# A change to a kernel

A Trainium2 kernel in raw Bass. Each change is traced through the code before it is run; then its result is given, and at the end why.

## The inputs

From the reference program:

~~~python
kernel_name = 'mk_gps_d2_gnn_r8_3b41a7'
~~~

The reference program's inputs, by name, type and shape:

~~~text
x: float32 [1250, 512]
src: int32 [20000]
dst: int32 [20000]
L0_gnn_W_self: float32 [512, 512]
L0_gnn_W_neigh: float32 [512, 512]
L0_gnn_bias: float32 [512]
L0_gnn_gamma: float32 [512]
L0_gnn_beta: float32 [512]
L0_mix_W_v: float32 [512, 512]
L0_mix_W_theta: float32 [512, 512]
L0_ffn_Wq: float32 [512, 1024]
L0_ffn_bq: float32 [1024]
L0_ffn_keys: float32 [8, 2, 256, 64]
L0_ffn_w_down: float32 [65536, 512]
L0_ffn_w_up: float32 [65536, 512]
L1_gnn_W_qkv: float32 [1536, 512]
L1_gnn_b_qkv: float32 [1536]
L1_gnn_W_ff: float32 [512, 512]
L1_gnn_b_ff: float32 [512]
L1_mix_w_qkv: float32 [1536, 512]
L1_mix_w_out: float32 [512, 512]
L1_mix_b_out: float32 [512]
L1_ffn_gw1: float32 [512, 256]
L1_ffn_gb1: float32 [256]
L1_ffn_gw2: float32 [256, 8]
L1_ffn_gb2: float32 [8]
L1_ffn_we1: float32 [8, 512, 1024]
L1_ffn_be1: float32 [8, 1024]
L1_ffn_we2: float32 [8, 1024, 512]
L1_ffn_be2: float32 [8, 512]
~~~

## The kernel

This version passes the check below. Parts that the changes do not touch are left out, as marked.

~~~python
from contextlib import ExitStack
import concourse.bass as bass
from concourse import mybir
F32 = mybir.dt.float32
F32R = mybir.dt.float32r
BF16 = mybir.dt.bfloat16
F16 = mybir.dt.float16
I32 = mybir.dt.int32
U32 = mybir.dt.uint32
U16 = mybir.dt.uint16
ALU = mybir.AluOpType
ACT = mybir.ActivationFunctionType
AX = mybir.AxisListType.X
P = 128
N = 1250
NT = -(-N // P)
NP = NT * P
TAIL = N - (NT - 1) * P
D = 512
KC = D // P
# ... lines 21 to 24 left out
HEADS = 8
NKEYS = 256
TOPK = 8
EXP = 8
HID = 1024
HC = HID // P
SPLIT = 4
# ... lines 32 to 34 left out
class Core:
    def __init__(self, nc, ctx, ins, out):
        self.nc, self.ctx, self.ins, self.out = nc, ctx, ins, out
        self.x = ctx.enter_context(nc.sbuf_tensor("x_rows", [P, NT, D], F32))
        self.xnT = ctx.enter_context(nc.sbuf_tensor("xnT", [P, KC, NP], F32))
        self.ident = ctx.enter_context(nc.sbuf_tensor("ident", [P, P], F32))
        self.shares = nc.dram_tensor("edge_shares", (NT, P, NT, P), F32, kind="Internal").ap()
# ... lines 42 to 47 stand in the diff
        self.live = []
        self.stage, self.passed = 0, None
    def sem(self, name):
        self.live.append(self.nc.alloc_semaphore(name=name))
        return self.live[-1]
    def end_stage(self):
        self.nc.clear_and_free_semaphores(self.live)
        self.live, self.passed = [], None
        self.nc.all_engine_barrier()
class RowStats:
    def __init__(self, c, st, tag):
        sb = lambda n, s: st.enter_context(c.nc.sbuf_tensor(tag + n, s, F32))
        self.c, self.stats, self.mv, self.rstd = c, sb("stats", [P, NT, 6]), sb("mv", [P, NT, 2]), sb("rstd", [P, NT])
        self.root = sb("root", [P, NT])
        self.s_mv, self.s_root = c.sem(tag + "moments"), c.sem(tag + "root")
    def moments(self, dve, part):
        lo, hi = ((0, SPLIT), (SPLIT, NT))[part]
        for t in range(lo, hi):
            dve.bn_stats(self.stats[:, t, :], self.c.x[:, t, :])
        dve.drain()
        for t in range(lo, hi):
            dve.bn_aggr(self.mv[:, t, :], self.stats[:, t, :])
        dve.drain()
        dve.tensor_scalar(self.rstd[:, lo:hi], self.mv[:, lo:hi, 1], EPS, None, ALU.add).then_inc(self.s_mv, 1)
        dve.wait_ge(self.s_root, part + 1)
        dve.reciprocal(self.rstd[:, lo:hi], self.root[:, lo:hi])
        dve.drain()
    def roots(self, act):
        for part, (lo, hi) in enumerate(((0, SPLIT), (SPLIT, NT))):
            act.wait_ge(self.s_mv, part + 1)
            act.activation(self.root[:, lo:hi], self.rstd[:, lo:hi], ACT.Sqrt).then_inc(self.s_root, 1)
    def normalise(self, dve, t, dst):
        one = bass.ds(t, 1)
        return dve.tensor_scalar(dst, self.c.x[:, one, :], self.mv[:, one, 0], self.rstd[:, one], ALU.subtract, ALU.mult)
# ... lines 82 to 89 left out
def stage_prepare(c, keep, ahead):
    nc, ins = c.nc, c.ins
    neigh, kv = keep
    ws, keys, bias, gamma = ahead
    with ExitStack() as st:
        sb = lambda n, s, d=F32: st.enter_context(nc.sbuf_tensor(n, s, d))
# ... lines 96 to 105 left out
        row = sb("row", [1, 6, NT * NG], F16)
# ... lines 107 to 109 left out
        node_i, node_id = sb("node_i", [P, NP], I32), sb("node_id", [P, NP], F16)
        zero = sb("zero", [P, D], BF16)
        hot_dst, hot_src = sb("hot_dst", [EC, 2, 4, P], BF16), sb("hot_src", [EC, 2, 4, NP], BF16)
        cnt16, mask, share, shareT = sb("cnt16", [P, 2, NP], U16), sb("mask", [P, 2, NP], BF16), sb("share", [P, NP]), sb("shareT", [P, NT, P])
        deg, rdeg, unlinked = sb("deg", [P, 2]), sb("rdeg", [P, 2]), sb("unlinked", [P, 1])
        psB, psT = ps("psB", [P, 6, D]), ps("psT", [P, 2, D])
        names = ("tail", "x0", "x", "edges_in", "w", "ahead", "id0", "id", "ones", "zero", "const", "edge_f", "ends", "edge_tr",
                 "edges", "bounds", "rows", "tr", "tdone", "gram", "gout", "flip", "flipped", "bar", "sum", "mm", "ev", "mean", "near", "nout",
# ... lines 118 to 124 left out
        def _(sp):
            sp.dma_start(edge_i[:, 0, :], ins["src"].rearrange("(g e) -> g e", g=NG)).then_inc(s["edges_in"], 16)
            sp.dma_start(edge_i[:, 1, :], ins["dst"].rearrange("(g e) -> g e", g=NG)).then_inc(s["edges_in"], 16)
            for name, lo, hi in (("x0", 0, SPLIT), ("x", SPLIT, NT - 1)):
                sp.dma_start(c.x[:, lo:hi, :], ins["x"][lo * P:hi * P, :].rearrange("(t p) d -> p t d", p=P)).then_inc(s[name], 16)
            sp.wait_ge(s["tail"], 1)
            sp.dma_start(c.x[0:TAIL, NT - 1, :], ins["x"][(NT - 1) * P:N, :]).then_inc(s["x"], 16)
            for w, name in ((wv, "W_vT"), (wth, "W_thetaT"), (wn, "W_neighT")):
                sp.dma_start(w[:, :, :], ins[name].rearrange("(k p) n -> p k n", p=P)).then_inc(s["w"], 16)
            sp.dma_start(beta[:, :], ins["beta"].partition_broadcast(P)).then_inc(s["w"], 16)
            sp.dma_start(ws[:, :, :], ins["W_selfT"].rearrange("(k p) n -> p k n", p=P)).then_inc(s["ahead"], 16)
            for dst, name in ((bias, "bias"), (gamma, "gamma")):
# ... lines 137 to 142 stand in the diff
                    sp.wait_ge(s["cnt_out"], j * 2 + (b + 1))
                    sp.dma_start(c.counts[bass.ds(t, 1), :, :].rearrange("a p n -> p (a n)"), cnt16[:, b, :]).then_inc(s[f"stored{b}"], 16)
                    sp.wait_ge(s["masked"], j * 2 + (b + 1))
                    sp.dma_start(c.masks[bass.ds(t, 1), :, :].rearrange("a p n -> p (a n)"), mask[:, b, :]).then_inc(s[f"stored{b}"], 16)
                    wait_alone(c, sp, s["turned_out"], j * 6 + (3 * b + 3))
                    sp.dma_start(c.shares[bass.ds(t, 1), :, :, :].rearrange("u p a n -> p (u a) n"), shareT[:, :, :]).then_inc(s["kept"], 16)
# ... lines 149 to 155 stand in the diff
            pool.wait_ge(s["tail"], 1)
            pool.memset(c.ident[:, :], 0.0).then_inc(s["id0"], 1)
            pool.wait_ge(s["id0"], 1)
            pool.affine_select(out=c.ident[:, :], in_=c.ident[:, :], compare_op=ALU.not_equal, fill=1.0,
                               base=0, pattern=[[-1, P]], channel_multiplier=1).then_inc(s["id"], 1)
            pool.memset(ones[:, :], 1.0).then_inc(s["ones"], 1)
            pool.memset(zero[:, :], 0.0).then_inc(s["zero"], 1)
            pool.iota(group_i[:, :], pattern=[[1, NG]], base=0, channel_multiplier=0).then_inc(s["const"], 1)
            pool.iota(tile_i[:, :], pattern=[[P, NT]], base=0, channel_multiplier=0).then_inc(s["const"], 1)
            pool.iota(node_i[:, :], pattern=[[1, NP]], base=0, channel_multiplier=0).then_inc(s["const"], 1)
# ... lines 166 to 171 left out
        def _(dve):
# ... lines 173 to 178 left out
            dve.memset(edges[:, :, NG:2 * NG], -2.0 * NP)
# ... lines 180 to 187 left out
            norm.moments(dve, 0)
# ... lines 189 to 191 left out
            norm.moments(dve, 1)
# ... lines 193 to 197 left out
            dve.tensor_scalar(tile_hi[:, :], tile_lo[:, :], float(P - 1), None, ALU.add)
# ... lines 199 to 202 left out
            dve.tensor_tensor(r[2], r[0], r[1], ALU.mult)
            dve.drain()
            dve.scalar_tensor_tensor(out=r[0], in0=r[2], scalar=-1000.0, in1=gid, op0=ALU.mult, op1=ALU.add)
            dve.scalar_tensor_tensor(out=r[1], in0=gid, scalar=1.0, in1=r[2], op0=ALU.add, op1=ALU.mult)
# ... lines 207 to 210 left out
            dve.tensor_scalar(bounds_f[:, 2, :], bounds_f[:, 0, :], 0.0, 1000.0, ALU.is_lt, ALU.mult)
            dve.drain()
            dve.tensor_tensor(bounds_f[:, 0, :], bounds_f[:, 0, :], bounds_f[:, 2, :], ALU.add)
# ... lines 214 to 216 left out
            dve.tensor_scalar(many_u[:, :], bounds_f[:, 3, :], 1.0, 1.0, ALU.max, ALU.add)
# ... lines 218 to 220 left out
            dve.wait_ge(s["tdone"], NT)
            dve.tensor_reduce(xsum[:, :], c.xnT[:, :, :], AX, ALU.add)
            dve.wait_ge(s["ones"], 1)
            dve.drain()
            for k in range(KC):
                bar = dve.tensor_scalar(xbar[:, k, :], ones[:, :], xsum[:, k:k + 1], 1.0 / N, ALU.mult, ALU.mult)
# ... lines 227 to 229 left out
            dve.tensor_tensor(beta[:, :], beta[:, :], psT[:, 1, :], ALU.add).then_inc(s["mean"], 1)
            dve.drain()
            dve.tensor_tensor(c.x[:, :, :], c.x[:, :, :], beta[:, :].unsqueeze(1).to_broadcast([P, NT, D]), ALU.add)
# ... lines 233 to 236 left out
            def one_hots(t, b):
# ... lines 238 to 243 left out
                with dve.Fori(0, many) as i:
                    for j in range(4):
                        at = bass.ds(first + i * 2 + j // 2, 1)
                        dve.wait_ge(s[f"hot_free{b}"], (before + i) * 4 + (j + 1))
                        dve.tensor_scalar(hot_dst[:, b, j, :], node_id[0:EC, 0:P], shifted[:, j % 2, at], None, ALU.is_equal)
                        dve.tensor_scalar(hot_src[:, b, j, :], node_id[0:EC, :], edges[:, j % 2, at], None,
# ... lines 250 to 265 left out
        def _(act):
            norm.roots(act)
            with act.Fori(0, NT // 2) as j:
                for b in range(2):
                    wait_alone(c, act, s["tr"], j * 2 + (b + 1))
                    act.activation(c.xnT[:, :, column(j * 2 + b)], psT[:, b, :].rearrange("p (k n) -> p k n", k=KC),
                                   ACT.Copy).then_inc(s["tdone"], 1)
# ... lines 273 to 278 left out
            for i in range(2 * KC):
                act.wait_ge(s["mm"], i + 1)
                dst, m, scale = (m1, KC - 1 - i, 1.0) if i < KC else (kv, i - KC, 1.0 / (N * D ** 0.5))
                act.activation(dst[:, m, :], psB[:, 4 + i % 2, :], ACT.Copy, scale=scale).then_inc(s["ev"], 1)
# ... lines 283 to 290 left out
            def counts(t, b):
# ... lines 292 to 295 left out
                act.activation(cnt16[:, b, :], C2[b][:, 0:NP], ACT.Copy, accum_out=deg[:, b:b + 1]).then_inc(s["cnt_out"], 1)
                act.activation(mask[:, b, :], C2[b][:, 0:NP], ACT.Relu, bias=unlinked[:, :], scale=NEG).then_inc(s["masked"], 1)
            def shares(t, b):
# ... lines 299 to 301 left out
                act.activation(share[:, :], cnt16[:, b, :], ACT.Copy, scale=rdeg[:, b:b + 1]).then_inc(s["share"], 1)
# ... lines 303 to 318 left out
        def _(pe):
            pe.wait_ge(s["id"], 1)
            pe.wait_ge(s["edge_f"], 1)
            for a in range(4):
                pe.transpose(psT[0:EC, 0, a * NG:(a + 1) * NG], edge_f[:, a // 2, a % 2 * EC:(a % 2 + 1) * EC],
                             c.ident[0:NG, 0:NG])
            pe.wait_ge(s["ends"], 1)
            for a in range(2):
                mm = pe.matmul(psT[0:1, 1, a * NG:(a + 1) * NG], ends[:, a:a + 1], c.ident[0:NG, 0:NG], start=True, stop=True)
# ... lines 328 to 330 left out
            def tile(t, b, first):
                pe.wait_ge(s["rows"], t + 1)
                if not first:
                    pe.wait_ge(s["tdone"], t - 1)
                for k in range(KC):
                    mm = pe.transpose(psT[:, b, k * P:(k + 1) * P], rows[:, b, k * P:(k + 1) * P], c.ident[:, :])
# ... lines 337 to 347 left out
            pe.wait_ge(s["tdone"], NT)
            pe.wait_ge(s["gout"], KC)
            for n in (3, 2, 1):
                for m in range(n):
                    mm = pe.transpose(FLIP[n][:, m * P:(m + 1) * P], gram[:, m, n * P:(n + 1) * P], c.ident[:, :])
# ... lines 353 to 396 left out
            def turn(t):
                pe.wait_ge(s["share"], t + 1)
                for g in range(3):
                    pe.wait_ge(s["turned_out"], t * 3 + (g - 1) if g else t * 3)
                    for a in range(4 * g, min(4 * g + 4, NT)):
                        mm = pe.transpose(psT[:, g % 2, a % 4 * P:(a % 4 + 1) * P], share[:, a * P:(a + 1) * P], c.ident[:, :])
# ... lines 403 to 409 left out
            turn(NT - 2)
            turn(NT - 1)
            pe.wait_ge(s["masked"], NT)
            for t in range(NT):
                if t >= 2:
                    pe.wait_ge(s["nout"], t - 1)
# ... lines 416 to 422 stand in the diff
    nc, ins = c.nc, c.ins
    neigh, kv = keep
    ws, keys, bias, gamma = ahead
# ... lines 426 to 432 stand in the diff
        stats1, mv1, rstd1, root1 = sb("stats1", [P, 6]), sb("mv1", [P, 2]), sb("rstd1", [P, 1]), sb("root1", [P, 1])
# ... lines 434 to 440 stand in the diff
        pick, chosen = sb("pick", [P, 4, TOPK, TOPK]), sb("chosen", [P, 4, TOPK])
# ... lines 442 to 462 stand in the diff
            pool.iota(number_i[:, :], pattern=[[1, TOPK]], base=0, channel_multiplier=0).then_inc(s["number0"], 1)
            pool.wait_ge(s["number0"], 1)
            pool.tensor_copy(number[:, :], number_i[:, :]).then_inc(s["number"], 1)
            for t in range(NT):
                for h in range(HEADS):
                    if h % 2 == 0:
                        pool.wait_ge(s["found"], t * STEPS + h // 2 + 1)
                    for k in range(TOPK):
                        nth = (t * HEADS + h) * TOPK + k
# ... lines 472 to 478 stand in the diff
            for b in range(2):
                for i in range(2):
                    dve.max(top[:, i, b, :], psS[:, i, NKEYS * b:NKEYS * (b + 1)])
            dve.drain()
            for b in range(2):
                for i in range(2):
                    find = dve.max_index(top_at[:, i, b, :], top[:, i, b, :], psS[:, i, NKEYS * b:NKEYS * (b + 1)])
            find.then_inc(s["scored"], 1)
        def choose(dve, q):
            h = q % STEPS * 2
            dve.tensor_tensor(pairs[:, :, :, :], top[:, 0, :, :].unsqueeze(3).to_broadcast([P, 2, TOPK, TOPK]),
                              top[:, 1, :, :].unsqueeze(2).to_broadcast([P, 2, TOPK, TOPK]), ALU.add)
# ... lines 491 to 495 left out
            dve.tensor_scalar(lowest[:, h:h + 2], best[:, h:h + 2, 0], -1.0, None, ALU.mult).then_inc(s["best"], 1)
# ... lines 497 to 500 left out
            dve.tensor_scalar(side[:, 1, :, :], best_at[:, :, :], TOPK - 1, None, ALU.bitwise_and)
            dve.drain()
            dve.tensor_tensor(pick[:, :, :, :].rearrange("p a k n -> p (a k) n"),
                              side[:, :, :, :].rearrange("p i b k -> p (i b k)").unsqueeze(2).to_broadcast([P, 4 * TOPK, TOPK]),
                              number[:, :].unsqueeze(1).to_broadcast([P, 4 * TOPK, TOPK]), ALU.is_equal)
            dve.drain()
            dve.tensor_tensor(pick[:, :, :, :], pick[:, :, :, :],
                              top_at[:, :, :, :].rearrange("p i b n -> p (i b) n").unsqueeze(2).to_broadcast([P, 4, TOPK, TOPK]),
                              ALU.mult)
            dve.drain()
            dve.tensor_reduce(chosen[:, :, :], pick[:, :, :, :], AX, ALU.add)
            dve.drain()
            dve.scalar_tensor_tensor(out=rows_at[:, h:h + 2, :], in0=chosen[:, 0:2, :], scalar=float(NKEYS), in1=chosen[:, 2:4, :],
                                     op0=ALU.mult, op1=ALU.add).then_inc(s["found"], 1)
        def shares_of(dve, q):
            h = q % STEPS * 2
            dve.wait_ge(s["soft"], 2 * q + 2)
            dve.reciprocal(rtotal[:, :], total[:, h:h + 2])
            dve.drain()
            dve.tensor_tensor(part[:, :, :], expo[:, h:h + 2, :], rtotal[:, :].unsqueeze(2).to_broadcast([P, 2, TOPK]), ALU.mult)
        def use(dve, t, h):
            b = h % 2
            for k in range(TOPK):
# ... lines 524 to 531 stand in the diff
        def layer_sum(dve, u):
            dve.wait_ge(s["layer"], u + 1)
            dve.tensor_tensor(h_sum[:, :], psH[:, 1, :], bias[:, :], ALU.add)
            dve.drain()
            dve.bn_stats(stats[:, :], h_sum[:, :])
            dve.drain()
            dve.bn_aggr(mv[:, :], stats[:, :])
            dve.drain()
            dve.tensor_scalar(rstd[:, :], mv[:, 1:2], EPS, None, ALU.add).then_inc(s["moments"], 1)
        def layer_norm(dve, u):
            dve.scalar_tensor_tensor(out=product[:, :], in0=h_sum[:, :], scalar=mv[:, 0:1], in1=gamma[:, :],
                                     op0=ALU.subtract, op1=ALU.mult)
            dve.tensor_tensor(c.x[:, u, :], c.x[:, u, :], psH[:, 0, :], ALU.add).then_inc(s["x1"], 1)
            dve.wait_ge(s["root"], u + 1)
            dve.reciprocal(rstd[:, :], root[:, :])
            dve.drain()
            dve.scalar_tensor_tensor(out=c.x[:, u, :], in0=product[:, :], scalar=rstd[:, 0:1], in1=c.x[:, u, :],
                                     op0=ALU.mult, op1=ALU.add)
# ... lines 550 to 554 left out
            dve.tensor_scalar(rstd1[:, :], mv1[:, 1:2], EPS, None, ALU.add).then_inc(s["moments1"], 1)
        def next_rows(dve, u):
            dve.wait_ge(s["root1"], u + 1)
            dve.reciprocal(rstd1[:, :], root1[:, :])
            dve.drain()
            dve.tensor_scalar(coming[:, u % 2, :], c.x[:, u, :], mv1[:, 0:1], rstd1[:, 0:1],
                              ALU.subtract, ALU.mult).then_inc(s["coming"], 1)
        @block.vector
        def _(dve):
# ... lines 564 to 566 left out
            dve.wait_ge(s["number"], 1)
# ... lines 568 to 594 left out
        def _(act):
# ... lines 596 to 606 left out
            def layer_root(u):
                act.wait_ge(s["moments"], u + 1)
                act.activation(root[:, :], rstd[:, :], ACT.Sqrt).then_inc(s["root"], 1)
            def x1_root(u):
                act.wait_ge(s["moments1"], u + 1)
                act.activation(root1[:, :], rstd1[:, :], ACT.Sqrt).then_inc(s["root1"], 1)
            def turned_rows(u):
                act.wait_ge(s["tr"], u + 1)
                act.activation(xT[:, :, :], psT[:, :].rearrange("p (k n) -> p k n", k=KC), ACT.Copy).then_inc(s["xT"], 1)
# ... lines 616 to 623 stand in the diff
            turned_rows(0)
            for b in range(2):
                queries(0, b)
            for q in range(2):
                for b in range(2):
                    queries(q + 1, b)
                soften(q)
            layer_root(1)
            for q in range(last_pair + 1):
# ... lines 633 to 638 left out
                diagonals(t, 2 * j + 1)
                if q + 3 <= last_pair:
                    queries(q + 3, 1)
                if j == 0 and t + 1 < NT:
                    turned_rows(t + 1)
                if q + 2 <= last_pair:
                    soften(q + 2)
# ... lines 646 to 658 stand in the diff
                        pe.wait_ge(s["share_in"], u * 16 + 16)
                    mm = pe.matmul(psH[:, 1, :], share[:, a, :], neigh[:, a, :], start=False, stop=a == NT - 1)
            if hi == PRODUCTS:
                mm.then_inc(s["layer"], 1)
        def project(pe, q, b):
            h = q % STEPS * 2 + b
# ... lines 665 to 679 left out
        def turn_rows(pe, u):
            pe.wait_ge(s["coming"], u + 1)
            for k in range(KC):
                mm = pe.transpose(psT[:, k * P:(k + 1) * P], coming[:, u % 2, k * P:(k + 1) * P], c.ident[:, :])
            mm.then_inc(s["tr"], 1)
        def accumulate(pe, t, h):
# ... lines 686 to 692 stand in the diff
            layer(pe, 0, 0, PRODUCTS)
            pe.wait_ge(s["w"], 32)
            turn_rows(pe, 0)
            pe.wait_ge(s["xT"], 1)
            for b in range(2):
                project(pe, 0, b)
# ... lines 699 to 702 left out
            layer(pe, 1, 0, PRODUCTS)
            for q in range(last_pair + 1):
# ... lines 705 to 714 left out
                if j and t + 2 < NT:
                    layer(pe, t + 2, (j - 1) * 6, (j - 1) * 6 + 3)
# ... lines 717 to 721 left out
                if j and t + 2 < NT:
                    layer(pe, t + 2, (j - 1) * 6 + 3, j * 6)
def layer0(c):
    with ExitStack() as st:
        sb = lambda n, s: st.enter_context(c.nc.sbuf_tensor(n, s, F32))
        keep = sb("neigh", [P, NT, D]), sb("kv", [P, KC, D])
        ahead = sb("ws", [P, KC, D]), sb("keys", [P, HEADS, NKEYS]), sb("bias", [P, D]), sb("gamma", [P, D])
        stage_prepare(c, keep, ahead)
        c.end_stage()
        stage_layer0(c, keep, ahead)
        c.end_stage()
PAIRS = HEADS // 2
def chunked(w):
    return w.rearrange("(k p) n -> p k n", p=P)
def transposed_norm(c, tag, ahead):
    nc = c.nc
    with ExitStack() as st:
        norm = RowStats(c, st, tag)
        rows = st.enter_context(nc.sbuf_tensor(tag + "rows", [P, 2, D], F32))
        psT = st.enter_context(nc.psum_tensor(tag + "psT", [P, 2, D], F32))
        s_rows, s_tr, s_out, s_ahead = (c.sem(tag + n) for n in ("rows_ready", "turned", "stored", "ahead"))
        block = st.enter_context(nc.Block())
        @block.sync
        def _(sp):
            for dst, src in ahead:
                sp.dma_start(dst, src).then_inc(s_ahead, 16)
            sp.wait_ge(s_ahead, 16 * len(ahead))
        @block.vector
        def _(dve):
            norm.moments(dve, 0)
            for b in range(2):
                norm.normalise(dve, b, rows[:, b, :]).then_inc(s_rows, 1)
            norm.moments(dve, 1)
# ... lines 755 to 759 left out
        def _(pe):
            pe.sem_inc(s_tr, 1)
            pe.sem_inc(s_out, 1)
            with pe.Fori(0, NT // 2) as j:
                for b in range(2):
                    pe.wait_ge(s_rows, j * 2 + (b + 1))
                    pe.wait_ge(s_out, j * 2 + b)
                    for k in range(KC):
                        mm = pe.transpose(psT[:, b, k * P:(k + 1) * P], rows[:, b, k * P:(k + 1) * P], c.ident[:, :])
                    mm.then_inc(s_tr, 1)
        @block.scalar
        def _(act):
            norm.roots(act)
            with act.Fori(0, NT // 2) as j:
                for b in range(2):
                    wait_alone(c, act, s_tr, j * 2 + (b + 2))
                    act.activation(c.xnT[:, :, column(j * 2 + b)], psT[:, b, :].rearrange("p (k n) -> p k n", k=KC),
                                   ACT.Copy).then_inc(s_out, 1)
def stage_token_mix(c, mix, weights, ahead):
    nc, ins = c.nc, c.ins
    with ExitStack() as st:
        sb = lambda n, s, d=F32: st.enter_context(nc.sbuf_tensor("t_" + n, s, d))
# ... lines 782 to 784 left out
        kT = sb("kT", [P, 2, NP])
# ... lines 786 to 795 left out
        def _(sp):
            for dst, src in ahead:
                sp.dma_start(dst, src).then_inc(s["ahead"], 16)
            sp.wait_ge(s["ahead"], 16 * len(ahead))
        @block.gpsimd
        def _(pool):
            pool.memset(kq[:, :, :], 0.0).then_inc(s["kq0"], 1)
            pool.memset(kT[:, :, N:NP], 0.0).then_inc(s["pad"], 1)
        @block.tensor
        def _(pe):
# ... lines 806 to 838 left out
            for m in range(PAIRS):
                if m >= 2:
                    pe.wait_ge(s["zout"], m - 1)
                pe.transpose(psM[:, 0:P], kq[:, m, :], c.ident[:, :]).then_inc(s["z"], 1)
# ... lines 843 to 854 left out
        def _(dve):
            dve.wait_ge(s["kq0"], 1)
            dve.wait_ge(s["pad"], 1)
            for t in range(NT):
# ... lines 859 to 869 left out
                dve.tensor_tensor(heads(q[:, t, :]), heads(qe[:, b, :]), qr[:, :].unsqueeze(2).to_broadcast([P, HEADS, D // HEADS]),
                                  ALU.mult).then_inc(s["qout"], 1)
                dve.drain()
            def lowest(m):
# ... lines 874 to 876 left out
                dve.tensor_scalar(low[:, m:m + 1], low[:, m:m + 1], -1.0, None, ALU.mult).then_inc(s["low"], 1)
            lowest(0)
            for m in range(PAIRS):
# ... lines 880 to 885 left out
                for i in range(2):
                    a = slice(64 * i, 64 * i + 64)
                    dve.tensor_scalar(kq[a, m, a], psM[a, a], rk[a, m:m + 1], None, ALU.mult).then_inc(s["kqout"], 1)
# ... lines 889 to 919 left out
def stage_projections(c, v, w, join_loads):
    nc, ins = c.nc, c.ins
    with ExitStack() as st:
        sb = lambda n, s, d=F32: st.enter_context(nc.sbuf_tensor("p3_" + n, s, d))
# ... lines 924 to 927 left out
        s = {n: c.sem("p3_" + n) for n in ("ahead", "b", "bq8", "made", "full", "split", "kept_0", "kept_1", "v", "vout")}
        block = st.enter_context(nc.Block())
        @block.sync
        def _(sp):
            sp.dma_start(bqk[:, :], ins["b_qkT"]).then_inc(s["b"], 16)
            sp.dma_start(bv[:, :], ins["b_v"].partition_broadcast(P)).then_inc(s["b"], 16)
            for dst, src in join_loads:
                sp.dma_start(dst, src).then_inc(s["ahead"], 16)
# ... lines 936 to 943 left out
            sp.wait_ge(s["ahead"], 16 * len(join_loads))
# ... lines 945 to 961 left out
        def _(act):
            act.wait_ge(s["bq8"], 1)
            for i in range(2 * PAIRS):
# ... lines 965 to 967 left out
                bias, scale = (bq8[:, i:i + 1], -64 ** -0.5) if i < PAIRS else (bqk[:, i:i + 1], 1.0)
                act.activation(full[:, i % 2, :], psP[:, i % 2, :, :].rearrange("p a n -> p (a n)")[:, 0:NP], ACT.Identity,
                               bias=bias, scale=scale).then_inc(s["full"], 1)
        @block.vector
        def _(dve):
            dve.wait_ge(s["b"], 32)
            dve.tensor_scalar(bq8[:, :], bqk[:, 0:PAIRS], -64 ** -0.5, None, ALU.mult).then_inc(s["bq8"], 1)
# ... lines 975 to 982 left out
            for t in range(NT):
                dve.wait_ge(s["v"], t + 1)
                dve.tensor_tensor(v[:, t, :], psV[:, t % 2, :], bv[:, :], ALU.add).then_inc(s["vout"], 1)
def stage_edge_attention(c, v, msg):
    nc = c.nc
    with ExitStack() as st:
        sb = lambda n, s, d=F32: st.enter_context(nc.sbuf_tensor("a_" + n, s, d))
# ... lines 990 to 999 left out
        U, GROUP = 2 * NT, 4
# ... lines 1001 to 1031 left out
        def _(pool):
            pool.memset(prob[:, :, N:NP], 0.0).then_inc(s["pad"], 1)
# ... lines 1034 to 1098 left out
        def _(dve):
# ... lines 1100 to 1102 left out
            def lowest(g, i):
# ... lines 1104 to 1110 left out
                dve.scalar_tensor_tensor(out=low[:, h:h + 1], in0=low[:, h:h + 1], scalar=-0.1 * NEG, in1=low[:, h:h + 1],
                                         op0=ALU.is_lt, op1=ALU.mult).then_inc(s["low"], 1)
            def weigh(g, i):
# ... lines 1114 to 1117 left out
                dve.scalar_tensor_tensor(out=prob[:, h, 0:N], in0=prob[:, h, 0:N], scalar=1.0, in1=cnt[:, b, 0:N],
                                         op0=ALU.min, op1=ALU.mult, accum_out=den[:, i:i + 1]).then_inc(s["weighed"], 1)
# ... lines 1120 to 1136 left out
        def _(act):
            act.sem_inc(s["msg"], 4)
            act.sem_inc(s["exp"], 2)
            def exponent(n, h):
                act.wait_ge(s["turned"], n * 3 + 3)
                act.wait_ge(s["low"], n + 5)
                act.activation(prob[:, h, 0:N], psS[:, h, 0:N], ACT.Exp, bias=low[:, h:h + 1], scale=-1.0).then_inc(s["exp"], 1)
# ... lines 1144 to 1149 left out
            def message(g, i):
                n, at, h = g * GROUP + i, g * 2 + i // 2, i % 2
                if h == 0:
                    act.wait_ge(s["rden"], at + 1)
                wait_alone(c, act, s["sums"], n + 3)
                act.activation(msg[:, bass.ds(at, 1), 64 * h:64 * h + 64].rearrange("p a n -> p (a n)"),
                               psT[:, 0, 2 * P + 64 * h:2 * P + 64 * h + 64], ACT.Copy, scale=rden[:, i:i + 1]).then_inc(s["msg"], 1)
# ... lines 1157 to 1175 left out
def stage_join(c, msg, mix, weights, ahead):
    nc = c.nc
    with ExitStack() as st:
        sb = lambda n, s, d=F32: st.enter_context(nc.sbuf_tensor("j_" + n, s, d))
# ... lines 1180 to 1182 left out
        stats, mv, var, root, rstd = sb("stats", [P, NT, 6]), sb("mv", [P, NT, 2]), sb("var", [P, NT]), sb("root", [P, NT]), sb("rstd", [P, NT])
        psT, psO, psN = ps("psT", [P, 2, D]), ps("psO", [P, 2, D]), ps("psN", [P, 2, D])
        s = {n: c.sem("j_" + n) for n in ("turned", "mT", "out", "sum_out", "var", "root", "rows", "norm_turned", "norm_out",
# ... lines 1186 to 1188 left out
        def _(sp):
            for dst, src in ahead:
                sp.dma_start(dst, src).then_inc(s["ahead"], 16)
# ... lines 1192 to 1196 left out
            sp.wait_ge(s["ahead"], 16 * len(ahead))
        @block.scalar
        def _(act):
            for t in range(NT + 2):
# ... lines 1201 to 1205 left out
                if 1 <= t <= NT:
                    act.wait_ge(s["var"], t)
                    act.activation(root[:, t - 1:t], var[:, t - 1:t], ACT.Sqrt).then_inc(s["root"], 1)
# ... lines 1209 to 1241 left out
        def _(dve):
            dve.tensor_tensor(bff[:, :], bff[:, :], bout[:, :], ALU.add)
            dve.drain()
            for t in range(NT + 1):
                if t < NT:
                    dve.wait_ge(s["out"], t + 1)
                    dve.tensor_tensor(y[:, t % 2, :], psO[:, t % 2, :], bff[:, :], ALU.add).then_inc(s["sum_out"], 1)
# ... lines 1249 to 1255 left out
                    dve.tensor_scalar(var[:, t:t + 1], mv[:, t, 1:2], EPS, None, ALU.add).then_inc(s["var"], 1)
                if t >= 1:
                    u = t - 1
                    dve.wait_ge(s["root"], u + 1)
# ... lines 1260 to 1264 left out
                    dve.tensor_scalar(rows[:, u % 2, :], c.x[:, u, :], mv[:, u, 0:1], rstd[:, u:u + 1],
                                      ALU.subtract, ALU.mult).then_inc(s["rows"], 1)
def stage_attention(c, ahead):
    ins = c.ins
    with ExitStack() as st:
        sb = lambda n, s: st.enter_context(c.nc.sbuf_tensor(n, s, F32))
# ... lines 1271 to 1294 left out
def stage_gate(c, route, weights, ahead):
    nc, ins = c.nc, c.ins
    share, slot_of, slots, first_block, block_count = route
    with ExitStack() as st:
        sb = lambda n, s, d=F32: st.enter_context(nc.sbuf_tensor("r_" + n, s, d))
# ... lines 1300 to 1304 left out
        at, expert_i, expert = sb("at", [P, NT, 8]), sb("expert_i", [P, EXP], I32), sb("expert", [P, EXP])
        gap, second, first, hit = sb("gap", [P, NT]), sb("second", [P, NT]), sb("first", [P, NT]), sb("hit", [P, 2, NT, EXP])
        part, comb = sb("part", [P, 2, NT, EXP]), sb("comb", [P, NT, EXP])
        member, below, ones = sb("member", [P, NT, EXP]), sb("below", [P, P]), sb("ones", [P, P])
        rank, tally, before = sb("rank", [P, NT, EXP]), sb("tally", [P, NT, EXP]), sb("before", [P, NT + 1, EXP])
# ... lines 1310 to 1323 left out
        def _(sp):
# ... lines 1325 to 1327 left out
            for dst, src in ahead:
                sp.dma_start(dst, src).then_inc(s["ahead"], 16)
# ... lines 1330 to 1335 left out
            sp.wait_ge(s["ahead"], 16 * len(ahead))
        @block.gpsimd
        def _(pool):
            pool.iota(expert_i[:, :], pattern=[[1, EXP]], base=0, channel_multiplier=0).then_inc(s["iota"], 1)
            pool.iota(row_id[:, :], pattern=[[P, NT]], base=0, channel_multiplier=1).then_inc(s["iota"], 1)
            pool.iota(spare[:, :], pattern=[[0, BLOCKS]], base=NP - 1, channel_multiplier=0).then_inc(s["iota"], 1)
# ... lines 1342 to 1352 left out
            pool.wait_ge(s["slot"], 1)
# ... lines 1354 to 1389 left out
        def _(act):
            for m in range(2):
                for i, (a, n) in enumerate(CHUNKS):
                    u = 3 * m + i
                    act.wait_ge(s["hidden"], u + 1)
                    act.activation(gT[:, m, a:a + n], psG[:, u % 2, 0:n], ACT.Relu, bias=gb1[:, m:m + 1]).then_inc(s["relu"], 1)
# ... lines 1396 to 1403 left out
        def _(dve):
# ... lines 1405 to 1437 left out
            dve.tensor_tensor(member[:, :, :], hit[:, 0, :, :], hit[:, 1, :, :], ALU.add).then_inc(s["both"], 1)
# ... lines 1439 to 1441 left out
            dve.tensor_tensor(comb[:, :, :], part[:, 0, :, :], part[:, 1, :, :], ALU.add).then_inc(s["comb"], 1)
# ... lines 1443 to 1475 left out
            dve.tensor_copy(slot_of[:, :, :], slot_f[:, :, :]).then_inc(s["slot"], 1)
            for t in range(NT):
                dve.wait_ge(s["bias"], t + 1)
                dve.tensor_tensor(c.x[:, t, :], c.x[:, t, :], psB[:, t % 2, :], ALU.add).then_inc(s["x"], 1)
def stage_expert_layers(c, route, weights):
    nc, ins = c.nc, c.ins
    share, slot_of, slots, first_block, block_count = route
    with ExitStack() as st:
        sb = lambda n, s, d=F32: st.enter_context(nc.sbuf_tensor("e_" + n, s, d))
        ps = lambda n, s: st.enter_context(nc.psum_tensor("e_" + n, s, F32))
        w1, w2, be1 = weights
        at, rows, rowsT = sb("at", [P, 1], U32), sb("rows", [P, D]), sb("rowsT", [P, KC, P])
        hT, y = sb("hT", [P, HC, P]), sb("y", [P, D])
        psT, psU, psY = ps("psT", [P, D]), ps("psU", [P, HC, P]), ps("psY", [P, D])
        s = {n: c.sem("e_" + n) for n in ("w0", "w1", "at", "rows", "turned", "rowsT", "up", "hidden", "gelu", "down", "y", "stored")}
# ... lines 1491 to 1498 left out
        def _(sp):
            def load(e, b):
                sp.dma_start(w1[:, b, :, :], ins["we1"][bass.ds(e, 1), :, :].rearrange("e (k p) n -> p (e k) n", p=P)).then_inc(s[f"w{b}"], 16)
                sp.dma_start(w2[:, b, :, :], ins["we2"][bass.ds(e, 1), :, :].rearrange("e (k p) n -> p (e k) n", p=P)).then_inc(s[f"w{b}"], 16)
# ... lines 1503 to 1510 left out
        def _(pool):
            total = total_of(pool)
            def fetch(n):
                wait_alone(c, pool, s["turned"], n)
                pool.tensor_copy(at[:, :], slots[:, bass.ds(n, 1)]).then_inc(s["at"], 1)
                wait_alone(c, pool, s["at"], n + 1)
                pool.indirect_dma_start(rows[:, :], None, c.norm_rows, bass.IndirectOffsetOnAxis(at[:, 0:1], 0)).then_inc(s["rows"], 16)
# ... lines 1518 to 1520 left out
            pool.tensor_copy(at[:, :], slots[:, 0:1]).then_inc(s["at"], 1)
            pool.wait_ge(s["at"], 1)
            pool.indirect_dma_start(rows[:, :], None, c.norm_rows, bass.IndirectOffsetOnAxis(at[:, 0:1], 0)).then_inc(s["rows"], 16)
# ... lines 1524 to 1586 left out
def stage_combine(c, route):
    nc = c.nc
    share, slot_of, slots, first_block, block_count = route
    depth = 8
    with ExitStack() as st:
# ... lines 1592 to 1596 left out
        def _(pool):
            for t in range(NT):
                for i in range(CHOICES):
# ... lines 1600 to 1602 left out
                    pool.indirect_dma_start(got[0:r, n % depth, :], None, c.slot_rows,
                                            bass.IndirectOffsetOnAxis(slot_of[0:r, i, t:t + 1], 0)).then_inc(s_got[n % depth], 16)
        @block.vector
        def _(dve):
            for t in range(NT):
                for i in range(CHOICES):
# ... lines 1609 to 1611 left out
                    dve.scalar_tensor_tensor(out=c.x[0:r, t, :], in0=got[0:r, n % depth, :], scalar=share[0:r, i, t:t + 1],
                                             in1=c.x[0:r, t, :], op0=ALU.mult, op1=ALU.add).then_inc(s_used, 1)
# ... lines 1614 to 1620 left out
def gate_weights(c, st):
    ins = c.ins
    sb = lambda n, s: st.enter_context(c.nc.sbuf_tensor("x_" + n, s, F32))
# ... lines 1624 to 1627 left out
def stage_experts(c, gate):
    ins = c.ins
    with ExitStack() as st:
        sb = lambda n, s, d: st.enter_context(c.nc.sbuf_tensor("x_" + n, s, d))
# ... lines 1632 to 1670 left out
def kernel(**inputs):
# ... lines 1672 to 1675 left out
    ins = {name: nc.dram_tensor("in_" + name, a.shape, mybir.dt.from_np(a.dtype), kind="ExternalInput").ap()
# ... lines 1677 to 1680 left out
~~~

## The check

Each version is built for the chip and then run in the instruction-level simulator with its race detector on. The run must end, and the outputs must be finite and agree with the reference within bounds. A version can fail by a data race, a semaphore race, a deadlock, NaN or inf, wrong values, a read of memory that it has not written, or a refusal by the build. The simulator fills memory that was never written with NaN and refuses most reads of bytes that still belong to an earlier tile.

## Change 1, to the kernel above

~~~diff
--- before.py
+++ after.py
@@ -42,6 +42,7 @@
         self.qk_parts = nc.dram_tensor("qk_parts", (2 * HEADS, 2, D // HEADS, NP), F32, kind="Internal").ap()
         self.masks = nc.dram_tensor("edge_masks", (NT, P, NP), BF16, kind="Internal").ap()
         self.counts = nc.dram_tensor("edge_counts", (NT, P, NP), U16, kind="Internal").ap()
+        self.xn_turned = nc.dram_tensor("xn_turned", (P, KC, NP), F32, kind="Internal").ap()
         self.norm_rows = nc.dram_tensor("norm_rows", (NP, D), F32, kind="Internal").ap()
         self.slot_list = nc.dram_tensor("slot_list", (BLOCKS * P, 1), U32, kind="Internal").ap()
         self.slot_rows = nc.dram_tensor("slot_rows", (BLOCKS * P, D), F32, kind="Internal").ap()
@@ -137,6 +138,8 @@
                 sp.dma_start(dst[:, :], ins[name].partition_broadcast(P)).then_inc(s["ahead"], 16)
             for i in range(2):
                 sp.dma_start(keys[64 * i:64 * i + 64, :, :], ins["keysT"][i]).then_inc(s["ahead"], 16)
+            sp.wait_ge(s["tdone"], NT)
+            sp.dma_start(c.xn_turned, c.xnT[:, :, :]).then_inc(s["ahead"], 16)
             with sp.Fori(0, NT // 2) as j:
                 for b in range(2):
                     t = j * 2 + b
@@ -149,7 +152,7 @@
             for b in range(2):
                 sp.wait_ge(s[f"stored{b}"], 16 * NT)
             sp.wait_ge(s["kept"], 16 * NT)
-            sp.wait_ge(s["ahead"], 80)
+            sp.wait_ge(s["ahead"], 96)
         @block.gpsimd
         def _(pool):
             pool.memset(c.x[96:P, NT - 1, :], 0.0).then_inc(s["tail"], 1)
@@ -416,7 +419,9 @@
                 for k in range(KC):
                     mm = pe.matmul(psB[:, t % 2, :], c.xnT[:, k, t * P:(t + 1) * P], wn[:, k, :], start=k == 0, stop=k == KC - 1)
                 mm.then_inc(s["near"], 1)
-RING = 16
+OWN_SLOTS = 16
+HELD = 3
+RING = OWN_SLOTS + KC * NP // (2 * D)
 STEPS = HEADS // 2
 PRODUCTS = 2 * KC + NT
 def stage_layer0(c, keep, ahead):
@@ -426,7 +431,9 @@
     with ExitStack() as st:
         sb = lambda n, s, d=F32: st.enter_context(nc.sbuf_tensor("m_" + n, s, d))
         ps = lambda n, s: st.enter_context(nc.psum_tensor("m_" + n, s, F32))
-        ring = sb("ring", [P, RING, 2 * D])
+        own = sb("ring", [P, OWN_SLOTS, 2 * D])
+        lent = c.xnT.rearrange("p k n -> p (k n)").rearrange("p (r d) -> p r d", d=2 * D)
+        xnT = sb("xnT", [P, 2, KC, P])
         wq, bq = sb("wq", [P, KC, HEADS * P]), sb("bq", [P, HEADS])
         share, h_sum = sb("share", [P, NT, P]), sb("h_sum", [P, D])
         stats, mv, rstd, root = sb("stats", [P, 6]), sb("mv", [P, 2]), sb("rstd", [P, 1]), sb("root", [P, 1])
@@ -434,7 +441,7 @@
         coming, xT = sb("coming", [P, 2, D]), sb("xT", [P, KC, P])
         qz = sb("qz", [P, 2, P])
         product = sb("product", [P, D])
-        diag = sb("diag", [P, 2 * TOPK, P])
+        diag = sb("diag", [P, HELD * TOPK, P])
         top, top_at = sb("top", [P, 2, 2, TOPK]), sb("top_at", [P, 2, 2, TOPK], U32)
         pairs, best = sb("pairs", [P, 2, TOPK, TOPK]), sb("best", [P, HEADS, TOPK])
         best_at, side = sb("best_at", [P, 2, TOPK], U32), sb("side", [P, 2, 2, TOPK], U32)
@@ -442,21 +449,28 @@
         number_i, number = sb("number_i", [P, TOPK], I32), sb("number", [P, TOPK])
         rows_at = sb("rows_at", [P, HEADS, TOPK], U32)
         lowest, expo, total = sb("lowest", [P, HEADS]), sb("expo", [P, HEADS, TOPK]), sb("total", [P, HEADS])
-        inner, part, rtotal = sb("inner", [P, 2, TOPK]), sb("part", [P, 2, TOPK]), sb("rtotal", [P, 2])
+        inner, part, rtotal = sb("inner", [P, HELD, TOPK]), sb("part", [P, 2, TOPK]), sb("rtotal", [P, 2])
         psT, psQ, psS, acc, psH = ps("psT", [P, D]), ps("psQ", [P, 2, D]), ps("psS", [P, 2, D]), ps("acc", [P, D]), ps("psH", [P, 2, D])
-        names = ("w", "number0", "number", "share_in", "layer", "moments", "root", "x1", "moments1", "root1",
+        names = ("w", "number0", "number", "share_in", "xn0", "xn1", "layer", "moments", "root", "x1", "moments1", "root1",
                  "coming", "tr", "xT", "q", "qT", "score", "scored", "best", "found", "soft", "inner", "diag", "slot_free", "x2")
         s = {n: c.sem("m_" + n) for n in names}
         s_land = [c.sem(f"m_landed{i}") for i in range(RING)]
         block = st.enter_context(nc.Block())
         last_pair = NT * STEPS - 1
+        def slot_of(nth):
+            i = nth % RING
+            return own[:, i, :] if i < OWN_SLOTS else lent[:, i - OWN_SLOTS, :]
         @block.sync
         def _(sp):
+            for t in range(2):
+                sp.dma_start(xnT[:, t, :, :], c.xn_turned[:, :, t * P:(t + 1) * P]).then_inc(s[f"xn{t}"], 16)
             sp.dma_start(share[:, :, :], c.shares[0].rearrange("p a n -> p a n")).then_inc(s["share_in"], 16)
             sp.dma_start(wq[:, :, :], ins["Wq"].rearrange("(k p) n -> p k n", p=P)).then_inc(s["w"], 16)
             sp.dma_start(bq[:, :], ins["bqT"]).then_inc(s["w"], 16)
             for t in range(1, NT):
                 sp.wait_ge(s["layer"], t)
+                if t + 1 < NT:
+                    sp.dma_start(xnT[:, (t + 1) % 2, :, :], c.xn_turned[:, :, (t + 1) * P:(t + 2) * P]).then_inc(s[f"xn{(t + 1) % 2}"], 16)
                 sp.dma_start(share[:, :, :], c.shares[t].rearrange("p a n -> p a n")).then_inc(s["share_in"], 16)
         @block.gpsimd
         def _(pool):
@@ -472,7 +486,7 @@
                         slot = nth % RING
                         if nth >= RING:
                             pool.wait_ge(s["slot_free"], nth - RING + 1)
-                        pool.indirect_dma_start(ring[:, slot, :], None, ins["table"],
+                        pool.indirect_dma_start(slot_of(nth), None, ins["table"],
                                                 bass.IndirectOffsetOnAxis(rows_at[:, h, k:k + 1], 0)).then_inc(s_land[slot], 16)
         def tops(dve, q):
             dve.wait_ge(s["score"], 2 * q + 2)
@@ -524,8 +538,8 @@
                 nth = (t * HEADS + h) * TOPK + k
                 slot = nth % RING
                 dve.wait_ge(s_land[slot], (nth // RING + 1) * 16)
-                dve.tensor_tensor_reduce(ring[:, slot, 0:D], ring[:, slot, 0:D], coming[:, t % 2, :], part[:, b, k:k + 1], 0.0,
-                                         ALU.mult, ALU.add, inner[:, b, k:k + 1]).then_inc(s["inner"], 1)
+                dve.tensor_tensor_reduce(slot_of(nth)[:, 0:D], slot_of(nth)[:, 0:D], coming[:, t % 2, :], part[:, b, k:k + 1], 0.0,
+                                         ALU.mult, ALU.add, inner[:, (t * HEADS + h) % HELD, k:k + 1]).then_inc(s["inner"], 1)
         def add_memory(dve, t):
             dve.wait_ge(s["slot_free"], (t + 1) * HEADS * TOPK)
             dve.tensor_tensor(c.x[:, t, :], c.x[:, t, :], acc[:, :], ALU.add).then_inc(s["x2"], 1)
@@ -616,8 +630,9 @@
             def diagonals(t, h):
                 for k in range(TOPK):
                     act.wait_ge(s["inner"], (t * HEADS + h) * TOPK + k + 1)
-                    act.activation(diag[:, h % 2 * TOPK + k, :], c.ident[:, :], ACT.Relu,
-                                   scale=inner[:, h % 2, k:k + 1]).then_inc(s["diag"], 1)
+                    at = (t * HEADS + h) % HELD
+                    act.activation(diag[:, at * TOPK + k, :], c.ident[:, :], ACT.Relu,
+                                   scale=inner[:, at, k:k + 1]).then_inc(s["diag"], 1)
             layer_root(0)
             x1_root(0)
             act.wait_ge(s["w"], 32)
@@ -646,13 +661,15 @@
                 if j == STEPS - 1 and t + 2 < NT:
                     layer_root(t + 2)
         def layer(pe, u, lo, hi):
-            if lo == 0 and u:
-                pe.wait_ge(s["x1"], u)
+            if lo == 0:
+                pe.wait_ge(s[f"xn{u % 2}"], u // 2 * 16 + 16)
+                if u:
+                    pe.wait_ge(s["x1"], u)
             for i in range(lo, hi):
                 if i < KC:
-                    mm = pe.matmul(psH[:, 0, :], c.xnT[:, i, u * P:(u + 1) * P], kv[:, i, :], start=i == 0, stop=i == KC - 1)
+                    mm = pe.matmul(psH[:, 0, :], xnT[:, u % 2, i, :], kv[:, i, :], start=i == 0, stop=i == KC - 1)
                 elif i < 2 * KC:
-                    mm = pe.matmul(psH[:, 1, :], c.xnT[:, i - KC, u * P:(u + 1) * P], ws[:, i - KC, :], start=i == KC, stop=False)
+                    mm = pe.matmul(psH[:, 1, :], xnT[:, u % 2, i - KC, :], ws[:, i - KC, :], start=i == KC, stop=False)
                 else:
                     a = i - 2 * KC
                     if a == 0:
@@ -686,7 +703,7 @@
             for k in range(TOPK):
                 nth = (t * HEADS + h) * TOPK + k
                 pe.wait_ge(s["diag"], nth + 1)
-                pe.matmul(acc[:, :], diag[:, h % 2 * TOPK + k, :], ring[:, nth % RING, D:2 * D],
+                pe.matmul(acc[:, :], diag[:, (t * HEADS + h) % HELD * TOPK + k, :], slot_of(nth)[:, D:2 * D],
                           start=h + k == 0, stop=h * TOPK + k == HEADS * TOPK - 1).then_inc(s["slot_free"], 1)
         @block.tensor
         def _(pe):
~~~

### Trace

1. The diff, hunk by hunk.
- Core: new DRAM tensor `xn_turned` (P, KC, NP), F32.
- stage_prepare, SP: `wait_ge(s["tdone"], NT)`, then a store of `c.xnT` counted on `ahead`.
- SP tail: the `ahead` wait goes from 80 to 96.
- Constants: OWN_SLOTS 16, HELD 3, RING = 16 + 4*1280//1024 = 21.
- stage_layer0 buffers: `own` (16 slots), `lent` (a view of `c.xnT`), and a local `xnT` [P, 2, KC, P].
- `diag` grows from 16 to 24 blocks and `inner` from 2 to 3 heads. Semaphores `xn0`, `xn1` and five more `m_landed` are added.
- SP loads of `xnT`: two at the start, then one per trip for t+1 < NT.
- Pool, DVE, ACT and PE use `slot_of(nth)` and the index `(t * HEADS + h) % HELD`.
- PE `layer` waits on `xn{u % 2}` and reads the local `xnT`.

2. The count on `ahead`. The printed increments are ws 16, bias and gamma 32, keys two times 16, in all 80. The new store makes 96, matching `sp.wait_ge(s["ahead"], 96)`. The Trainium skill's page on DMA says only the full count means all data landed, and 96 is the full sum. Both the read of `c.xnT` and the DRAM write are therefore finished before `end_stage` and its barrier.

3. Is `c.xnT` complete when it is stored? ACT writes `column(j * 2 + b)` for j 0..4 and b 0..1, ten tiles, each with one increment of `tdone`. The value 10 covers all 1280 columns. The tail tile has TAIL = 98 real rows; the memset of 96:P and the following load of 0:98 fill the rest. DVE's reduce and PE's matmuls only read `c.xnT` beside the DMA read, and no printed line of this stage rewrites it after `tdone`. This closes.

4. Can the new SP wait close a cycle? SP's input loads (x, edges, w, beta, ahead) are all issued before it. ACT's tdone loop needs `tr` from PE, PE needs `rows` from DVE, and the rows need x and roots. The later SP work (`cnt_out`, `masked`, `turned_out`) is output of ACT that follows its tdone loop in program order. Nothing printed before `tdone` = 10 needs a store from that loop. No cycle is found.

5. The view `lent`. `c.xnT` is [128, 4, 1280]; "p (k n)" gives 5120 elements, and d = 1024 gives r = 5. `slot_of` maps i = 16..20 to lent 0..4, all inside the row. Every slot is [P, 1024], and its slices 0:512 and 512:1024 fit the old operands. Partitions stay in dim 0. Is `rearrange` legal directly on the handle? Other printed lines index first, but this is ordinary reshaping of a tensor, and no printed line refuses it; a little doubt about the build remains.

6. Does anything in stage_layer0 still need the old `c.xnT`? The two matmul lines were its readers in `layer`, and both now take `xnT[:, u % 2, ...]`. After the stage, `transposed_norm` rewrites all ten columns of `c.xnT` before use as a turned norm. Gathers into lent slots are awaited through `s_land` by DVE, so none is in flight at the end. The overwritten contents are needed only through `xn_turned`.

7. Space in the layer stage, in bytes per partition. x, xnT and neigh: 61440. ident 512 gives 61952. kv, ws and keys 24576 give 86528. bias and gamma 4096 give 90624. own 65536 gives 156160. Local xnT 4096 gives 160256. wq and bq 16416 give 176672. share and h_sum 7168 give 183840. The two sets of statistics, 80, give 183920. coming, xT, qz and product 9216 give 193136. diag 24 * 512 = 12288 gives 205424. The small tiles from top to rtotal come to 3176, giving 208600. The Trainium skill's SBUF page gives about 208 KiB usable. The margin is about 4,200 bytes, which also holds some rounding of the small tiles. It fits. PSUM is unchanged at 1+2+2+1+2 = 8 banks. Semaphores are 26 + 21 = 47, below the 256 on the core, of which some are reserved.

8. The local xnT double buffer. At the start tile 0 goes to buffer 0 (xn0 = 16) and tile 1 to buffer 1 (xn1 = 16). Trip t=1 waits `layer` >= 1 and loads tile 2 into buffer 0, whose reader was layer 0. PE waits for u=2: 2//2*16+16 = 32, the full count. Trip t=5 waits layer 5 and loads tile 6 into buffer 0, last read by layer 4; PE waits 64 for u=6. Trip t=8 loads tile 9, with wait 80 on xn1 (tiles 1, 3, 5, 7, 9). Trip t=9 loads none. `layer` is raised by the last product, after earlier matmuls, and the Trainium skill's TensorE page says matmuls complete in program order. Each xn semaphore has one DMA in flight at a time, because the next is issued only after a layer that waited on the previous one.

9. Does a split layer skip the wait? The calls for u >= 2 cover 0..3, 3..6, 6..9, 9..12, 12..15, 15..18 at j = 1, 2, 3. Only the first has `lo == 0`, and later pieces follow it on PE. Its load was issued after layer u-1, whose products come earlier on PE. That load does not depend on the current layer, so no deadlock arises.

10. Ring reuse. Gather nth waits `slot_free` >= nth-20, so matmul nth-21 is complete. For nth=21: slot 0, wait 1. For nth=320: slot 5, wait 300, DVE needs 16*16 = 256 on `s_land[5]`. For nth=639: slot 9, wait 619, DVE needs 31*16 = 496. Matmul m follows `diag` m, which follows `inner` m, so DVE has also finished with the slot and has consumed its landing count. One DMA per landing semaphore is in flight.

11. Is `inner` safe with a ring longer than 16? Head g uses block g % 3, so item nth overwrites item nth-24. DVE first waits for landing of nth, which implies matmul nth-21, hence every earlier matmul, hence ACT's read of `inner` nth-24. With two heads the distance 16 would fall short of 21; with three, 24 >= 21 closes it. Items 0..23 have no predecessor.

12. `diag` has the same distance. ACT writes item nth after `inner` nth, which stands behind landing nth and matmul nth-21; the block was read by matmul nth-24. At t=1, h=0, g=8 gives block 2, and DVE, ACT and PE all compute it from `t * HEADS + h`. The carry across tiles agrees.

13. `rows_at` has four pairs. Does the longer ring let Pool lag more behind DVE's rewrite? A rewrite for pair q+4 is safe if DVE has used pair q, which waits for its landings. The ring length does not enter. The exact order of `choose` and `use` on DVE is in omitted lines that this change does not alter. `part` is written and read by DVE alone, and its index stays `b`.

14. Weighing. The riskiest new access is a gather into lent `c.xnT`. It closes by the `ahead` wait of 96 with the stage barrier, and by `layer` reading only the local copy. The next risk is reuse of `inner` and `diag`, closed by 24 >= 21. What remains is the space margin of about 4 KiB and the handle's `rearrange`. The forecast is a pass.

Verdict before the run: it passes the check (chance of passing: 88 in 100).

### Result

The version passed the check. It also gave the right result on a Trainium2 chip.

## Why change 1 passed

A near version failed with a data race:

~~~text
RaceCondition: Single-core race (core 0)
WRITE(m_inner) without proper synchronization with prior op READ(m_inner) which is Activation instruction #134, but this WRITE is only synchronized with Activation instructions through #133.
Prior Instruction I-7052 : ACT Activation wait:S[m_inner]>=17 out=[dt.float32@m_diag_set:[[2048, 128], [1, 128]]] in=[dt.float32@ident_set:[[128, 128], [1, 128]], 0, dt.float32@m_inner_set:[[16, 128], [1, 1]], 0] func=ActivationFunctionType.Relu  update:S[m_diag]++1
[cut]
~~~

From that version to this one:

~~~diff
--- before.py
+++ after.py
@@ -421,4 +421,5 @@
                 mm.then_inc(s["near"], 1)
 OWN_SLOTS = 16
+HELD = 3
 RING = OWN_SLOTS + KC * NP // (2 * D)
 STEPS = HEADS // 2
@@ -441,5 +442,5 @@
         qz = sb("qz", [P, 2, P])
         product = sb("product", [P, D])
-        diag = sb("diag", [P, 2 * TOPK, P])
+        diag = sb("diag", [P, HELD * TOPK, P])
         top, top_at = sb("top", [P, 2, 2, TOPK]), sb("top_at", [P, 2, 2, TOPK], U32)
         pairs, best = sb("pairs", [P, 2, TOPK, TOPK]), sb("best", [P, HEADS, TOPK])
@@ -449,5 +450,5 @@
         rows_at = sb("rows_at", [P, HEADS, TOPK], U32)
         lowest, expo, total = sb("lowest", [P, HEADS]), sb("expo", [P, HEADS, TOPK]), sb("total", [P, HEADS])
-        inner, part, rtotal = sb("inner", [P, 2, TOPK]), sb("part", [P, 2, TOPK]), sb("rtotal", [P, 2])
+        inner, part, rtotal = sb("inner", [P, HELD, TOPK]), sb("part", [P, 2, TOPK]), sb("rtotal", [P, 2])
         psT, psQ, psS, acc, psH = ps("psT", [P, D]), ps("psQ", [P, 2, D]), ps("psS", [P, 2, D]), ps("acc", [P, D]), ps("psH", [P, 2, D])
         names = ("w", "number0", "number", "share_in", "xn0", "xn1", "layer", "moments", "root", "x1", "moments1", "root1",
@@ -539,5 +540,5 @@
                 dve.wait_ge(s_land[slot], (nth // RING + 1) * 16)
                 dve.tensor_tensor_reduce(slot_of(nth)[:, 0:D], slot_of(nth)[:, 0:D], coming[:, t % 2, :], part[:, b, k:k + 1], 0.0,
-                                         ALU.mult, ALU.add, inner[:, b, k:k + 1]).then_inc(s["inner"], 1)
+                                         ALU.mult, ALU.add, inner[:, (t * HEADS + h) % HELD, k:k + 1]).then_inc(s["inner"], 1)
         def add_memory(dve, t):
             dve.wait_ge(s["slot_free"], (t + 1) * HEADS * TOPK)
@@ -630,6 +631,7 @@
                 for k in range(TOPK):
                     act.wait_ge(s["inner"], (t * HEADS + h) * TOPK + k + 1)
-                    act.activation(diag[:, h % 2 * TOPK + k, :], c.ident[:, :], ACT.Relu,
-                                   scale=inner[:, h % 2, k:k + 1]).then_inc(s["diag"], 1)
+                    at = (t * HEADS + h) % HELD
+                    act.activation(diag[:, at * TOPK + k, :], c.ident[:, :], ACT.Relu,
+                                   scale=inner[:, at, k:k + 1]).then_inc(s["diag"], 1)
             layer_root(0)
             x1_root(0)
@@ -702,5 +704,5 @@
                 nth = (t * HEADS + h) * TOPK + k
                 pe.wait_ge(s["diag"], nth + 1)
-                pe.matmul(acc[:, :], diag[:, h % 2 * TOPK + k, :], slot_of(nth)[:, D:2 * D],
+                pe.matmul(acc[:, :], diag[:, (t * HEADS + h) % HELD * TOPK + k, :], slot_of(nth)[:, D:2 * D],
                           start=h + k == 0, stop=h * TOPK + k == HEADS * TOPK - 1).then_inc(s["slot_free"], 1)
         @block.tensor
~~~

The place most likely to break is reuse of `inner` and `diag`. In `use`, no wait of DVE names the release of either buffer. Before each write of `inner` the printed guard is `dve.wait_ge(s_land[slot], (nth // RING + 1) * 16)`; other DVE waits, such as the one on `soft`, order some earlier ACT work. The gather behind it waited `slot_free` >= nth-20, so matmul nth-21 and, through `diag`, ACT's read of `inner` nth-21 are finished. With `HELD = 3` the block written at nth was last used at nth-24, which is covered. ACT's write of `diag` follows `inner` nth and inherits the same order.

The near version has the same RING of 21 but two heads, a distance of 16. Its message names a WRITE of `m_inner` against an ACT read with `wait:S[m_inner]>=17`, which is item 16, the `inner` and `diag` block of head 2. The next write there with two heads is item 32. Its landing orders only items up to 11, so item 16 is not covered. The message agrees: the write is synchronized only through Activation #133, and the read is #134. That point may lie past item 11, because waits such as the one on `soft` also order ACT work, but it stops short of item 16. The message as shown does not print the writing instruction; by the index `inner[:, b, k:k + 1]`, item 32 is the first to rewrite item 16's place.

In the kernel before the change RING was 16, equal to the two-head distance, and the landing wait just sufficed. The rule comes from the code: where the landing wait is the only order, the reuse distance in items must be at least RING. The message confirms it.

The trace in hindsight. The forecast was right. Step 11 decided it: "24 >= 21 closes it", with two heads' 16 named as too short, which is the near version's fault. Step 12 carries it to `diag`.

Step 7 recounts: 208600 of about 208 KiB leaves about 4,200. Its sum for the small tiles rests on their printed shapes, and the built version fits. Step 5's doubt about `rearrange` on the handle is settled by the build.

Steps 2 and 4 count increments and a cycle partly from printed lines only; lines of stage_prepare are left out. Step 13 rests on the omitted order of `choose` and `use`; the run and the chip result give no fault there. Step 9 is off by one: the load of tile u is issued once `layer` has reached u-1, which means after layer u-2, not after layer u-1. Its conclusion stands, since layer u-2 comes earlier on PE and the load does not depend on layer u.

To carry over. When a ring is deepened, look for other buffers whose reuse was ordered only through that ring's free-slot wait, and check that each one's reuse distance in items is at least the new ring length.
